# A change to a kernel

A Trainium2 kernel in raw Bass. Each change is traced through the code before it is run; then its result is given, and at the end why.

## The inputs

From the reference program:

~~~python
kernel_name = 'mk_perceiver_d1_seqx_r4_7192e1'
~~~

The reference program's inputs, by name, type and shape:

~~~text
x: float32 [8, 64, 256]
ctx_1024: float32 [8, 1601, 256]
L0_xattn_Wq: float32 [256, 256]
L0_xattn_bq: float32 [256]
L0_xattn_Wk: float32 [256, 256]
L0_xattn_bk: float32 [256]
L0_xattn_Wv: float32 [256, 256]
L0_xattn_bv: float32 [256]
L0_xattn_Wo: float32 [256, 256]
L0_xattn_bo: float32 [256]
L0_attn_Wq: float32 [256, 256]
L0_attn_bq: float32 [256]
L0_attn_Wk: float32 [256, 256]
L0_attn_bk: float32 [256]
L0_attn_Wv: float32 [256, 256]
L0_attn_bv: float32 [256]
L0_ffn_centroids: float32 [8, 256]
L0_ffn_routing_bias: float32 [8]
L0_ffn_Wfc_r: float32 [8, 1024, 256]
L0_ffn_Wproj_r: float32 [8, 256, 1024]
L0_ffn_Wfc_sh: float32 [2, 1024, 256]
L0_ffn_Wproj_sh: float32 [2, 256, 1024]
~~~

## The kernel

This version passes the check below. Parts that the changes do not touch are left out, as marked.

~~~python
from contextlib import ExitStack
import concourse.bass as bass
from concourse import mybir
ALU = mybir.AluOpType
ACT = mybir.ActivationFunctionType
AX_X = mybir.AxisListType.X
F32 = mybir.dt.float32
F32R = mybir.dt.float32r
U32 = mybir.dt.uint32
P = 128
D = 256
C = D // P
B, SQ, KV = 8, 64, 1601
T = B // 2
N = B * SQ
F = 1024
J = F // P
SHARED, ROUTED, TOP = 2, 8, 2
# ... lines 19 to 27 left out
OVER = (TOP * N - ROUTED) // P
SLOTS = ROUTED + OVER
DIRECT = 2
RING = 4
LEAD = 3
HALF = N // 2
UNITS = 2 * SHARED * J
# ... lines 35 to 40 left out
def plan():
    order = []
# ... lines 43 to 55 left out
    order += [("T", t, 0), ("probT", late), ("T", t, 1), ("mixT", c), ("T", t, 2), ("z", late), ("T", t, 3),
# ... lines 57 to 59 left out
              ("W", t, 11, KT), ("lead", 1), ("split", 6), ("probT", c), ("lead", 2), ("split", 7), ("unit", 0),
              ("mixT", t), ("z", c), ("unit", 1),
              ("proj", t), ("norm3", c),
              ("unit", 2), ("norm2", t), ("split", 8), ("unit", 3), ("xn3T", c), ("xn2T", t),
              ("split", 9), ("unit", 4), ("tq", t), ("split", 10), ("unit", 5), ("sc", t), ("split", 11), ("unit", 6),
              ("exp2", t), ("v", t), ("unit", 7), ("split", 12), ("split", 13), ("probT", t), ("route", 0),
# ... lines 66 to 79 stand in the diff
        def sem(name):
            return whole.enter_context(nc.semaphore(name))
        ident = sb("ident", [P, P])
        mask = sb("mask", [P, P])
        neghalf = sb("neghalf", [P, T])
        tri = sb("tri", [P, P])
        ones = sb("ones", [P, P])
# ... lines 87 to 98 stand in the diff
        cq = sb("cq", [P, T])
        stats = sb("stats", [P, T, 6])
        mv = sb("mv", [P, T, 2])
        veps = sb("veps", [P, T])
        rstd = sb("rstd", [P, T])
# ... lines 104 to 116 left out
        idxf = sb("idxf", [P, T, TOP])
        hot = sb("hot", [P, TOP, T, ROUTED])
        gat = sb("gat", [P, TOP, T, ROUTED])
        chosen = sb("chosen", [P, T, ROUTED])
        before = sb("before", [P, T, ROUTED])
        total = sb("total", [P, ROUTED])
        rank = sb("rank", [P, T, ROUTED])
        count = sb("count", [P, ROUTED])
        over = sb("over", [P, 3, ROUTED])
        ones8 = sb("ones8", [P, ROUTED])
        after = sb("after", [P, OVER, ROUTED])
        expert_f = sb("expert_f", [P, SLOTS])
        expert_of = sb("expert_of", [P, SLOTS], U32)
        base = sb("base", [P, 2, ROUTED])
        row = sb("row", [P, T, ROUTED])
        first = sb("first", [P, T, ROUTED])
        rows_of_f = sb("rows_of_f", [P, TOP, T])
        rows_of = sb("rows_of", [P, TOP, T], U32)
        g2 = sb("g2", [P, TOP, T])
        gap = sb("gap", [P, T])
# ... lines 137 to 144 stand in the diff
        with ExitStack() as phase1:
            sb("room_for_expert0", [P, J, STEP_W], F32, phase1)
            ctx, ctxT = [None, None], [None, None]
            for i in range(2):
# ... lines 149 to 156 left out
            wrow = sb("wrow", [P, 2, D + 1], F32, phase1)
            product = sb("product", [P, D], F32, phase1)
            qT = sb("qT", [P, C, N], F32, phase1)
# ... lines 160 to 170 left out
        with ExitStack() as shared_phase:
            raw[0] = sb("raw0", [P, J, STEP_W], F32, shared_phase)
            whi[0] = sb("whi0", [P, J, STEP_W], F32R, shared_phase)
            wlo[0] = sb("wlo0", [P, J, STEP_W], F32R, shared_phase)
            raw[1] = sb("raw1", [P, J, STEP_W], F32, shared_phase)
            whi[1] = sb("whi1", [P, J, STEP_W], F32R, shared_phase)
            wlo[1] = sb("wlo1", [P, J, STEP_W], F32R, shared_phase)
        ring, dhi, dlo = [None] * RING, [None, None], [None, None]
# ... lines 179 to 185 stand in the diff
        ring[1] = sb("ring1", [P, J, STEP_W])
        picked = sb("picked", [P, TOP, T, D])
        y_rows = sb("y_rows", [P, SLOTS, D])
        sb("rest_of_wlo1", [P, (2 * J * STEP_W - TOP * N // P * D) // D - SLOTS, D])
        ring[2] = sb("ring2", [P, J, STEP_W])
        ring[3] = sb("ring3", [P, J, STEP_W])
        dhi[0] = sb("dhi0", [P, J, D], F32R)
        dlo[0] = sb("dlo0", [P, J, D], F32R)
# ... lines 194 to 201 stand in the diff
        PT = 4
        PO = 6
        CHAIN = 7
        def chain_bank(t):
            return CHAIN if t < T - 1 else PT + 1
        V_BANKS = (PT, PT, 3, PT + 1)
        LATE_BANKS = (PO, 3, CHAIN, PT + 1)
        x_in, query_squares_in, squares_in, cols_in, rows_in = (
            sem("x_in"), sem("query_squares_in"), sem("squares_in"), sem("cols_in"), sem("rows_in"))
        ctx_in = [sem("ctx0_in"), sem("ctx1_in")]
# ... lines 212 to 218 stand in the diff
        fold_ps, fold_act, fold_dve = sem("fold_ps"), sem("fold_act"), sem("fold_dve")
        var_ready, rstd_ready = sem("var_ready"), sem("rstd_ready")
        xn1_ready, xT_ps, xT_sb, q_ps, q_sb = (
            sem("xn1_ready"), sem("xT_ps"), sem("xT_sb"), sem("q_ps"), sem("q_sb"))
        scores_ps, nb_ready, exp_done = sem("scores_ps"), sem("nb_ready"), sem("exp_done")
        probT_ps, probT_act, probT_dve = sem("probT_ps"), sem("probT_act"), sem("probT_dve")
        pv_ps, mix_ready, mixT_ps, mixT_sb = sem("pv_ps"), sem("mix_ready"), sem("mixT_ps"), sem("mixT_sb")
        proj_ps, x1_ready, xn2_ready, xn2T_ps, xn2T_sb = (
            sem("proj_ps"), sem("x1_ready"), sem("xn2_ready"), sem("xn2T_ps"), sem("xn2T_sb"))
        tq_ps, tq_sb, c2_sb = sem("tq_ps"), sem("tq_sb"), sem("c2_sb")
        sc2_ps, sm_ready, nb2_ready, prob2_ready = (
            sem("sc2_ps"), sem("sm_ready"), sem("nb2_ready"), sem("prob2_ready"))
        v_ps, v_sb, prob2T_ps, prob2T_sb = sem("v_ps"), sem("v_sb"), sem("prob2T_ps"), sem("prob2T_sb")
        z_ps, x2_ready, xn3_ready, xn3T_ps, xn3T_sb = (
            sem("z_ps"), sem("x2_ready"), sem("xn3_ready"), sem("xn3T_ps"), sem("xn3T_sb"))
        xh_ready, xl_ready = sem("xh_ready"), sem("xl_ready")
        route_ps, rz_ready, sig_ready, gap_ready, tanh_done = (
# ... lines 236 to 243 stand in the diff
        down_ps = sem("down_ps")
        results_zeroed, places_ready, combined_ps = sem("results_zeroed"), sem("places_ready"), sem("combined_ps")
# ... lines 246 to 253 stand in the diff
        y_ready, y_out = sem("y_ready"), sem("y_out")
        H_BANKS = (0, 1, 4)
        SHARED_BANK = 2
        SLOT_OUT_BANKS, SLOT_X_BANK = (4, 6), 5
        ROUTE_BANK, RANK_BANK = 6, 7
        ORDER = plan()
        NORMS = {item: 2 + n for n, item in enumerate(item for item in ORDER if item[0] in ("proj", "z"))}
        def unit_at(n):
            return (n // J) % SHARED, n % J, n // (SHARED * J)
        block = whole.enter_context(nc.Block())
        @block.sync
        def _(sp):
            sp.dma_start(squares[:, 0:2], squares_d[:, 0:2]).then_inc(query_squares_in, 16)
            sp.dma_start(cols[:, :, :], cols_d.rearrange("(c p) n -> p c n", p=P)).then_inc(cols_in, 16)
            def load_ctxT(t):
                if t >= 2:
                    sp.wait_ge(scores_ps, SCH * (t - 1))
                for half, part in enumerate((ctxT_start_d, ctxT_rest_d)):
                    sp.dma_start(ctxT[t % 2][half][:, :, :, :], part[t]).then_inc(ctxT_in[t % 2][half], 16)
            def load_ctx(t):
                if t >= 2:
                    sp.wait_ge(pv_ps, t - 1)
                sp.dma_start(ctx[t % 2][:, :, 0:KT - 1, :], ctx_d[t]).then_inc(ctx_in[t % 2], 16)
                sp.dma_start(ctx[t % 2][0:KREM, :, KT - 1, :], ctx_rest_d[t]).then_inc(ctx_in[t % 2], 16)
            load_ctxT(0)
            sp.dma_start(squares[:, 2:7], squares_d[:, 2:7]).then_inc(squares_in, 16)
            load_ctx(0)
            sp.dma_start(rows[:, :], rows_d.partition_broadcast(P)).then_inc(rows_in, 16)
# ... lines 282 to 285 left out
            load_ctx(T - 1)
            sp.dma_start(raw[0][:, :, :], experts_d[0]).then_inc(raw_in[0], 16)
            sp.wait_ge(pv_ps, T - 1)
            sp.wait_ge(scores_ps, SCH * (T - 1))
# ... lines 290 to 299 stand in the diff
            sp.wait_ge(pv_ps, T)
            load(2, 2)
            load(3, 3)
            sp.wait_ge(wlo_ready, J)
            load(0, 0)
            sp.wait_ge(wlo_ready, 2 * J)
            load(1, 1)
            slots_x = slot_x_d.rearrange("(s p) d -> p s d", p=P)
            def load_rows(b, slot):
# ... lines 309 to 323 stand in the diff
                load(b, expert)
            with sp.Fori(1, SLOTS // RING) as turn:
                for b in range(RING):
                    feed(b, turn * RING + b)
            for b in range(SLOTS % RING):
                feed(b, SLOTS - SLOTS % RING + b)
            sp.wait_ge(y_rows_out, 16 * (SLOTS - DIRECT))
            results = results_d[0:TOP * N].rearrange("(k t p) d -> p k t d", k=TOP, p=P)
            for k in range(TOP):
                sp.dma_start(picked[:, k, :, :], results[:, k, :, :]).then_inc(picked_in[k], 16)
            for half in range(2):
                sp.wait_ge(y_ready, half + 1)
                sp.dma_start(out_d[half * HALF:(half + 1) * HALF, :].rearrange("(t p) d -> p t d", p=P),
                             xs[:, 2 * half:2 * half + 2, :]).then_inc(y_out, 16)
            sp.wait_ge(y_out, 16 * 2)
        @block.gpsimd
        def _(pool):
            own = [0]
            def link(ins):
                own[0] += 1
                ins.then_inc(pool_own, 1)
                pool.wait_ge(pool_own, own[0])
            pool.memset(neghalf[:, :], -0.5).then_inc(consts, 1)
            link(pool.memset(ident[:, :], 0.0))
            pool.affine_select(out=ident[:, :], in_=ident[:, :], compare_op=ALU.not_equal, fill=1.0, base=0,
                               pattern=[[-1, P]], channel_multiplier=1).then_inc(consts, 1)
            pool.memset(ones[:, :], 1.0).then_inc(consts, 1)
            link(pool.memset(mask[:, :], 0.0))
            link(pool.affine_select(out=mask[:, :], in_=mask[:, :], compare_op=ALU.is_ge, fill=MASKED, base=0,
                                    pattern=[[-1, P]], channel_multiplier=1))
            pool.memset(mask[SQ:P, 0:SQ], MASKED).then_inc(consts, 1)
            pool.wait_ge(consts, 4)
# ... lines 356 to 362 stand in the diff
            link(pool.iota(over_no[:, :, :], pattern=[[1, OVER], [0, ROUTED]], base=0, channel_multiplier=0,
# ... lines 364 to 375 stand in the diff
                      allow_small_or_imprecise_dtypes=True).then_inc(consts, 1)
            pool.wait_ge(consts, 7)
            pool.wait_ge(var_ready, 1)
            pool.tensor_tensor(rstd[:, :], veps[:, :], neghalf[:, :], ALU.pow).then_inc(rstd_ready, 1)
            for what, *args in ORDER:
                if what in ("proj", "z"):
                    t, = args
                    pool.wait_ge(var_ready, NORMS[what, t])
                    pool.tensor_tensor(rstd[:, t:t + 1], veps[:, t:t + 1], neghalf[:, t:t + 1], ALU.pow
                                       ).then_inc(rstd_ready, 1)
# ... lines 386 to 420 stand in the diff
                return pe.matmul(out, lhsT, rhs, start=first, stop=last)
            def fold(b, left, right):
                for m in range(C):
                    for k in range(C):
# ... lines 425 to 446 left out
            pe.wait_ge(consts, 7)
            for t in range(T):
                pe.wait_ge(xn1_ready, t + 1)
                for c in range(C):
                    ins = pe.transpose(bank(PT + t // 2, (t % 2) * D + c * P, P),
                                       xn[:, t, c * P:(c + 1) * P], ident[:, :])
# ... lines 453 to 533 left out
            def chain_xn2T(t):
                pe.wait_ge(xn2_ready, t + 1)
                for c in range(C):
                    ins = pe.transpose(bank(chain_bank(t), c * P, P), xn[:, t, c * P:(c + 1) * P], ident[:, :])
# ... lines 538 to 569 left out
            def chain_xn3T(t):
                pe.wait_ge(xn3_ready, t + 1)
# ... lines 572 to 619 left out
            def unit_down(n):
# ... lines 621 to 631 left out
                ins.then_inc(down_ps, 1)
            def unit_hidden(n):
# ... lines 634 to 637 left out
                pe.wait_ge(wlo_ready, J * e + j + 1)
                hidden(n, slice(half * HALF, (half + 1) * HALF))
            def unit(n):
# ... lines 641 to 643 left out
            def slot_rows(b, n):
                pe.wait_ge(xrow_in[b], 16 * n)
                for c in range(C):
                    ins = pe.transpose(bank(SLOT_X_BANK, c * P, P), xrow[:, b, c * P:(c + 1) * P], ident[:, :])
                ins.then_inc(xrowT_ps, 1)
# ... lines 649 to 665 left out
            def slot_down(slot, b, half):
                if half == 0:
                    pe.wait_ge(y_rows_ready, slot + 1)
# ... lines 669 to 675 left out
                if half == 1:
                    ins.then_inc(slot_down_ps, 1)
            def combine(n):
                pe.wait_ge(places_ready, n + 1)
                for part, ready, done in ((last_hi, last_hi_ready, False), (last_lo, last_lo_ready, n == DIRECT - 1)):
                    pe.wait_ge(ready, n + 1)
                    for t in range(T):
# ... lines 683 to 685 left out
                        if part is last_lo and t % 2 == 1:
                            ins.then_inc(combined_ps, 1)
            def slot_step(slot, b, n, last=False):
                slot_hidden(b, 1)
                after, n_after = (b + 1) % RING, n + (b + 1) // RING
                if not last:
                    slot_rows(after, n_after)
                slot_down(slot, b, 0)
# ... lines 694 to 697 left out
                slot_down(slot, b, 1)
            pe.wait_ge(gelu_done, UNITS)
            slot_start(0, 0, 1)
            with pe.Fori(0, SLOTS // RING) as turn:
                for b in range(RING):
                    slot_step(turn * RING + b, b, turn + 1)
            for b in range(SLOTS % RING):
                slot = SLOTS - SLOTS % RING + b
                slot_step(slot, b, SLOTS // RING + 1, last=slot == SLOTS - 1)
            combine(DIRECT - 1)
        @block.scalar
        def _(act):
            act.dma_start(xs[:, :, :], x_d.rearrange("(t p) d -> p t d", p=P)).then_inc(x_in, 16)
# ... lines 711 to 768 left out
            def split(q):
                e, j = q // J, q % J
# ... lines 771 to 774 left out
                if q == J:
                    act.wait_ge(pv_ps, T)
                split_high(j, e % 2)
            def stage(n):
# ... lines 779 to 783 left out
                if n >= LEAD:
                    act.wait_ge(down_ps, n - LEAD + 1)
                act.activation(hhi[:, n % LEAD, :], hraw[:, n % LEAD, :], ACT.Copy).then_inc(hhi_ready, 1)
            def unit(n):
                if n + LEAD < UNITS:
# ... lines 789 to 794 left out
            def gates():
                act.wait_ge(gap_ready, 1)
                act.activation(gap[:, :], gap[:, :], ACT.Tanh, scale=0.5).then_inc(tanh_done, 1)
            def split_down(b, half):
                steps = slice(4 * half, 4 * half + 4)
                act.activation(dhi[b % 2][:, steps, :], ring[b][:, steps, C * P:STEP_W], ACT.Copy
                               ).then_inc(dhi_ready, 1)
            def first_split_down(half):
                act.wait_ge(ring_in[0], 16)
                split_down(0, half)
# ... lines 805 to 811 left out
            mine = {"T": probT_copy, "exp": exps, "xn2T": xn2T_copy, "tq": tq_copy, "exp2": exp2,
                    "probT": prob2T_copy, "xn3T": xn3T_copy, "split": split, "unit": unit,
                    "lead": stage, "sigmoid": route, "gates": gates,
                    "slot_down": first_split_down}
            for what, *args in ORDER:
                if what in mine:
                    mine[what](*args)
            def slot_features(slot, half):
                act.wait_ge(slot_hidden_ps, 2 * slot + half + 1)
                act.activation(slot_h[:, half, :], bank(H_BANKS[half]), ACT.Gelu).then_inc(slot_gelu, 1)
                act.wait_ge(slot_gelu, 2 * slot + half + 1)
                act.activation(slot_hhi[:, half, :], slot_h[:, half, :], ACT.Copy).then_inc(slot_hhi_ready, 1)
# ... lines 824 to 830 stand in the diff
                slot_features(slot, 1)
                if not last:
                    after, n_after = (b + 1) % RING, n + (b + 1) // RING
                    act.wait_ge(ring_in[after], 16 * n_after)
                    split_down(after, 0)
                    slot_features(slot + 1, 0)
                    split_down(after, 1)
            slot_features(0, 0)
            with act.Fori(0, SLOTS // RING) as turn:
                for b in range(RING):
                    slot_step(turn * RING + b, b, turn + 1)
            for b in range(SLOTS % RING):
                slot = SLOTS - SLOTS % RING + b
                slot_step(slot, b, SLOTS // RING + 1, last=slot == SLOTS - 1)
                if b >= SLOTS % RING - DIRECT:
                    last_high(slot - (SLOTS - DIRECT), b)
        @block.vector
        def _(dve):
            own = [0]
            def link(ins):
                own[0] += 1
                ins.then_inc(dve_own, 1)
                dve.wait_ge(dve_own, own[0])
            def stats_of(t):
                link(dve.bn_stats(stats[:, t, :], xs[:, t, :]))
                link(dve.bn_aggr(mv[:, t, :], stats[:, t, :]))
# ... lines 857 to 866 stand in the diff
            for t in range(T):
                ins = dve.bn_stats(stats[:, t, :], xs[:, t, :])
            link(ins)
            for t in range(T):
                ins = dve.bn_aggr(mv[:, t, :], stats[:, t, :])
            link(ins)
            dve.tensor_scalar(veps[:, :], mv[:, :, 1], EPS, None, ALU.add).then_inc(var_ready, 1)
            dve.wait_ge(consts, 7)
            dve.wait_ge(cols_in, 16)
            def spread(n, col):
                for c in range(C):
                    ins = dve.tensor_scalar(bcast[:, n, c, :], ones[:, :], cols[:, c, col:col + 1], None, ALU.mult)
                ins.then_inc(bcast_ready, 1)
# ... lines 880 to 886 stand in the diff
            dve.tensor_scalar(vecs[:, 0:C], bank(1, D + 1, C), SCALE, None, ALU.mult).then_inc(fold_dve, 1)
            dve.wait_ge(fold_dve, 1)
            for t in range(T):
                link(q_dot_bk(cq[:, t:t + 1], t, 0))
            spread(1, XBV)
            spread(2, ABK)
            def max_chunk(t, ch):
                dve.wait_ge(scores_ps, SCH * t + ch + 1)
                ins = dve.tensor_reduce(cmax[:, ch:ch + 1], psum[:, scols(ch)], AX_X, ALU.max)
                if ch == SCH - 1:
                    link(ins)
                    link(dve.tensor_reduce(small[:, 0:1], cmax[:, :], AX_X, ALU.max))
                    link(dve.tensor_tensor(small[:, 1:2], small[:, 0:1], cq[:, t:t + 1], ALU.add))
                    if t >= 1:
                        dve.wait_ge(exp_done, SCH * t)
                    dve.tensor_tensor(nb[:, :], cq[:, t:t + 1], small[:, 1:2], ALU.subtract).then_inc(nb_ready, 1)
# ... lines 903 to 906 left out
            dve.tensor_tensor(mix[:, :], bank(PO, 0, D), rows[:, 0:D], ALU.add).then_inc(fold_dve, 1)
            def bias_folds():
                dve.wait_ge(fold_ps, 6)
                dve.tensor_scalar(vecs[:, C:2 * C], bank(CHAIN, D + 1, C), SCALE, None, ALU.mult).then_inc(fold_dve, 1)
                dve.tensor_scalar(wrow[:, 1, :], bank(CHAIN, 0, D + 1), SCALE, None, ALU.mult).then_inc(fold_dve, 1)
                dve.wait_ge(fold_dve, 2)
                for t in range(T):
                    ins = dve.tensor_tensor(xs[:, t, :], xs[:, t, :], mix[:, :], ALU.add)
# ... lines 915 to 920 left out
            def mix_scale(t):
                dve.wait_ge(exp_done, SCH * (t + 1))
                link(dve.tensor_reduce(small[:, 2:3], lsum[:, t % 2, :], AX_X, ALU.add))
                link(dve.reciprocal(linv[:, 0:1], small[:, 2:3]))
                dve.wait_ge(pv_ps, t + 1)
                dve.tensor_scalar(mix[:, :], bank(PO, 0, D), linv[:, 0:1], None, ALU.mult).then_inc(mix_ready, 1)
# ... lines 927 to 930 left out
            def x1_add(t):
                dve.wait_ge(proj_ps, t + 1)
                dve.tensor_tensor(xs[:, t, :], bank(chain_bank(t), 0, D), xs[:, t, :], ALU.add).then_inc(x1_ready, 1)
# ... lines 934 to 939 left out
            def softmax2(t):
                dve.wait_ge(sc2_ps, t + 1)
                dve.wait_ge(c2_sb, t + 1)
                dve.tensor_tensor(sm[:, :], bank(chain_bank(t), 0, P), mask[:, :], ALU.add).then_inc(sm_ready, 1)
                dve.wait_ge(sm_ready, t + 1)
                link(dve.tensor_reduce(small2[:, 0:1], sm[:, :], AX_X, ALU.max))
                link(dve.tensor_tensor(small2[:, 1:2], small2[:, 0:1], c2[:, :], ALU.add))
                dve.tensor_tensor(nb2[:, :], c2[:, :], small2[:, 1:2], ALU.subtract).then_inc(nb2_ready, 1)
            def v_copy(t):
                dve.wait_ge(v_ps, t + 1)
                dve.tensor_tensor(v2[:, :], bank(V_BANKS[t], 0, D), rows[:, D:2 * D], ALU.add).then_inc(v_sb, 1)
            def x2_add(t):
# ... lines 952 to 954 left out
                dve.scalar_tensor_tensor(xs[:, t, :], bank(LATE_BANKS[t], 0, D), linv[:, 1:2], xs[:, t, :],
                                         ALU.mult, ALU.add).then_inc(x2_ready, 1)
                dve.wait_ge(x2_ready, t + 1)
                stats_of(t)
# ... lines 959 to 965 stand in the diff
                dve.tensor_tensor(xl[:, :, tok], xT[:, :, tok], xh[:, :, tok].bitcast(F32), ALU.subtract
                                  ).then_inc(xl_ready, 1)
            def x1_stats(t):
                x1_add(t)
# ... lines 970 to 974 left out
            def split_low(q, j, w):
                dve.wait_ge(whi_ready, q + 1)
                dve.tensor_tensor(wlo[w][:, j, :], raw[w][:, j, :], whi[w][:, j, :].bitcast(F32), ALU.subtract
                                  ).then_inc(wlo_ready, 1)
            def stage(n):
                dve.wait_ge(hhi_ready, n + 1)
                dve.tensor_tensor(hlo[:, n % LEAD, :], hraw[:, n % LEAD, :], hhi[:, n % LEAD, :].bitcast(F32),
                                  ALU.subtract).then_inc(hlo_ready, 1)
            def unit(n):
                if n + LEAD < UNITS:
                    stage(n + LEAD)
            def route():
# ... lines 987 to 989 left out
                dve.tensor_tensor(rz[:, 1, :, :], z,
                                  rows[:, 2 * D:2 * D + ROUTED].unsqueeze(1).to_broadcast([P, T, ROUTED]),
                                  ALU.add).then_inc(rz_ready, 1)
            def top2():
                dve.wait_ge(sig_ready, 1)
                sgf = sg[:, :, :, :].rearrange("p a t e -> p (a t e)")
                link(dve.tensor_scalar(sgf, sgf, 1.0, None, ALU.add))
# ... lines 997 to 1004 left out
            def mark():
                link(dve.tensor_copy(idxf[:, :, :], idx8[:, :, 0:TOP]))
                for k in range(TOP):
                    ins = dve.tensor_tensor(hot[:, k, :, :], iota8[:, :, :],
                                            idxf[:, :, k:k + 1].to_broadcast([P, T, ROUTED]), ALU.is_equal)
                link(ins)
            def choices():
                link(dve.tensor_tensor(chosen[:, :, :], hot[:, 0, :, :], hot[:, 1, :, :], ALU.add))
                for t in range(1, T):
                    link(dve.tensor_tensor(before[:, t, :], before[:, t - 1, :], chosen[:, t - 1, :], ALU.add))
                dve.tensor_tensor(total[:, :], before[:, T - 1, :], chosen[:, T - 1, :], ALU.add
                                  ).then_inc(chosen_ready, 1)
            def place():
                dve.wait_ge(rank_ps, 1)
                dve.tensor_copy(rank[:, :, :].rearrange("p t e -> p (t e)"), bank(RANK_BANK, 0, T * ROUTED))
                link(dve.tensor_copy(count[:, :], bank(RANK_BANK, T * ROUTED, ROUTED)))
                link(dve.tensor_scalar(over[:, 0, :], count[:, :], P + 0.5, None, ALU.is_gt))
                for most in (2 * P, 3 * P):
                    link(dve.scalar_tensor_tensor(over[:, 0, :], count[:, :], most + 0.5, over[:, 0, :],
                                                  ALU.is_gt, ALU.add))
            def place_experts():
                link(dve.tensor_tensor_scan(over[:, 1, :], ones8[:, :], over[:, 0, :], 0.0, ALU.mult, ALU.add))
                link(dve.tensor_tensor(over[:, 2, :], over[:, 1, :], over[:, 0, :], ALU.subtract))
                link(dve.tensor_scalar(base[:, 0, :], over[:, 2, :], ROUTED - 1.0, float(P), ALU.add, ALU.mult))
                link(dve.tensor_tensor(base[:, 1, :], iota128[:, :], base[:, 0, :], ALU.subtract))
            def place_rows():
                link(dve.tensor_scalar(first[:, :, :], rank[:, :, :], P - 0.5, None, ALU.is_lt))
                link(dve.tensor_tensor(first[:, :, :], first[:, :, :],
                                       base[:, 1, :].unsqueeze(1).to_broadcast([P, T, ROUTED]), ALU.mult))
                link(dve.tensor_tensor(row[:, :, :], rank[:, :, :],
                                       base[:, 0, :].unsqueeze(1).to_broadcast([P, T, ROUTED]), ALU.add))
                link(dve.tensor_tensor(row[:, :, :], row[:, :, :], first[:, :, :], ALU.add))
            def place_tokens():
                for k in range(TOP):
                    ins = dve.tensor_tensor(gat[:, k, :, :], hot[:, k, :, :], row[:, :, :], ALU.mult)
                link(ins)
                link(dve.tensor_reduce(rows_of_f[:, :, :], gat[:, :, :, :], AX_X, ALU.add))
                dve.tensor_copy(rows_of[:, :, :], rows_of_f[:, :, :]).then_inc(rows_of_ready, 1)
            def tables():
                link(dve.tensor_tensor(after[:, :, :], over[:, 1, :].unsqueeze(1).to_broadcast([P, OVER, ROUTED]),
                                       over_no[:, :, :], ALU.is_le))
                link(dve.tensor_reduce(expert_f[:, ROUTED:SLOTS], after[:, :, :], AX_X, ALU.add))
                link(dve.tensor_scalar(expert_f[:, ROUTED:SLOTS], expert_f[:, ROUTED:SLOTS], ROUTED - 1.0, None,
# ... lines 1048 to 1054 stand in the diff
                link(dve.tensor_reduce(g2[:, :, :], gat[:, :, :, :], AX_X, ALU.add))
# ... lines 1056 to 1068 stand in the diff
                dve.tensor_tensor(dlo[b % 2][:, steps, :], ring[b][:, steps, C * P:STEP_W],
                                  dhi[b % 2][:, steps, :].bitcast(F32), ALU.subtract).then_inc(dlo_ready, 1)
            mine = {"T": probT_copy, "bias_folds": bias_folds, "S": max_chunk, "W": weigh, "mixT": mixT_copy, "proj": x1_stats,
                    "norm2": norm2, "norm3": norm3,
                    "tq": c2_dot, "sc": softmax2, "v": v_copy, "z": x2_add, "xn3T": split_x,
                    "split": lambda q: split_low(q, q % J, q // J % 2),
                    "unit": unit, "lead": stage, "sigmoid": route, "top2": top2,
# ... lines 1076 to 1082 stand in the diff
            def low_features(slot, half):
                dve.wait_ge(slot_hhi_ready, 2 * slot + half + 1)
                dve.tensor_tensor(slot_hlo[:, half, :], slot_h[:, half, :], slot_hhi[:, half, :].bitcast(F32),
                                  ALU.subtract).then_inc(slot_hlo_ready, 1)
            def add_picked(k):
                dve.wait_ge(picked_in[k], 16)
                link(dve.tensor_tensor(xs[:, :, :], xs[:, :, :], picked[:, k, :, :], ALU.add))
# ... lines 1090 to 1102 stand in the diff
                    low_features(slot + 1, 0)
                else:
                    for k in range(TOP):
                        add_picked(k)
                if direct is not None:
# ... lines 1108 to 1114 stand in the diff
                                      ALU.mult).then_inc(y_rows_ready, 1)
                if not last:
                    split_down(slot + 1, (b + 1) % RING, 1)
            dve.memset(c2[:, :], 0.0).then_inc(y_rows_ready, 2)
            low_features(0, 0)
            with dve.Fori(0, SLOTS // RING) as turn:
                for b in range(RING):
                    slot_step(turn * RING + b, b)
            for b in range(SLOTS % RING):
                slot = SLOTS - SLOTS % RING + b
                slot_step(slot, b, slot - (SLOTS - DIRECT) if slot >= SLOTS - DIRECT else None)
            for half in range(2):
                dve.wait_ge(combined_ps, 2 * (DIRECT - 1) + half + 1)
                flat = xs[:, 2 * half:2 * half + 2, :].rearrange("p t d -> p (t d)")
                dve.tensor_tensor(flat, bank(SHARED_BANK + half), flat, ALU.add).then_inc(y_ready, 1)
def kernel(**inputs):
    import numpy as np
    import concourse.bacc as bacc
    from concourse import mybir as mb
    from concourse.bass_utils import run_bass_kernel_spmd
    a = {k: np.asarray(v) for k, v in inputs.items()}
    def up(w):
        return w.reshape(-1, J, P, C, P).transpose(0, 4, 1, 3, 2).reshape(-1, P, J, C * P)
    def down(w):
        return w.reshape(-1, D, J, P).transpose(0, 3, 2, 1)
# ... lines 1140 to 1143 left out
    squares = np.concatenate([squares, beside[:, :, None]], axis=2)
    ctx = a["ctx_1024"].reshape(T, 2, KV, D)
    whole = (KT - 1) * P
    ctxT = ctx.reshape(T, 2, KV, C, P).transpose(0, 4, 1, 3, 2)
    arrays = {
        "x_in_dram": a["x"].reshape(N, D),
# ... lines 1150 to 1158 left out
        "experts_dram": np.concatenate([
            np.concatenate([up(a["L0_ffn_Wfc_sh"]), down(a["L0_ffn_Wproj_sh"])], axis=3),
            np.concatenate([up(a["L0_ffn_Wfc_r"]), down(a["L0_ffn_Wproj_r"])], axis=3)]),
    }
    arrays = {k: np.ascontiguousarray(v) for k, v in arrays.items()}
# ... lines 1164 to 1172 stand in the diff
~~~

## The check

Each version is built for the chip and then run in the instruction-level simulator with its race detector on. The run must end, and the outputs must be finite and agree with the reference within bounds. A version can fail by a data race, a semaphore race, a deadlock, NaN or inf, wrong values, a read of memory that it has not written, or a refusal by the build. The simulator fills memory that was never written with NaN and refuses most reads of bytes that still belong to an earlier tile. The race detector takes semaphore waits and drains, with what follows from them, as order. Queue order serves between TensorE's matmuls and transposes, except in the row-tile case below; on another engine it does not order a compute instruction's write after an earlier compute instruction's read, whatever the distance. It also counts as data races, when nothing orders them, two engines on one PSUM bank and 32-partition quadrant, reads included; two matmuls from different row tiles of one tiling mode into one bank and quadrant; and two Pool instructions in which different Q7 cores both read or both write the same 16 partitions, the cores being counted from each operand's start partition. A wait on an engine's compute instruction covers its earlier compute instructions. Most reads of SBUF or PSUM bytes last written under another tensor's name are refused, padding included.

## Change 1, to the kernel above

~~~diff
--- before.py
+++ after.py
@@ -66,14 +66,14 @@
               ("unit", 8), ("split", 14), ("z", t), ("route", 1), ("unit", 9), ("norm3", t), ("split", 15),
               ("route", 2), ("unit", 10), ("xn3T", t), ("unit", 11), ("route", 3), ("sigmoid", ),
               ("top2", ), ("indices", ),
-              ("unit", 12), ("hot", ), ("choices", ), ("unit", 13), ("unit", 14), ("unit", 15), ("rank", ),
+              ("unit", 12), ("hot", ), ("choices", ), ("gap", ), ("unit", 13), ("unit", 14), ("unit", 15), ("gates", ), ("rank", ),
               ("place", ), ("place_experts", ), ("unit", 16), ("place_rows", ), ("place_tokens", ),
-              ("unit", 17), ("tables", ), ("unit", 18), ("gap", ), ("unit", 19), ("gates", ), ("unit", 20),
+              ("unit", 17), ("tables", ), ("unit", 18), ("unit", 19), ("unit", 20),
               ("unit", 21), ("unit", 22), ("unit", 23)]
     order += [("unit", 24), ("slot_down", 0), ("unit", 25), ("unit", 26), ("slot_down", 1), ("unit", 27),
               ("unit", 28), ("unit", 29), ("unit", 30), ("unit", 31), ("slot_rows", )]
     return order
-def build(nc, x_d, ctx_d, ctx_rest_d, ctxT_start_d, ctxT_rest_d, squares_d, cols_d, rows_d, experts_d, out_d, slot_x_d, notes_d, results_d):
+def build(nc, x_d, ctx_d, ctx_rest_d, ctxT_start_d, ctxT_rest_d, squares_d, cols_d, rows_d, experts_d, out_d, slot_x_d, results_d):
     with ExitStack() as whole:
         def sb(name, shape, dt=F32, stack=whole):
             return stack.enter_context(nc.sbuf_tensor(name, shape, dt))
@@ -87,12 +87,12 @@
         iota8 = sb("iota8", [P, T, ROUTED])
         iota128 = sb("iota128", [P, ROUTED])
         over_no = sb("over_no", [P, OVER, ROUTED])
-        zeros = sb("zeros", [P, D])
+        empty_row = sb("empty_row", [P, D + 2])
         cols = sb("cols", [P, C, NCOLS])
         rows = sb("rows", [P, 2 * D + ROUTED])
         vecs = sb("vecs", [P, 2 * C])
         xs = sb("xs", [P, T, D])
-        xn = sb("xn", [P, T, D])
+        xn = sb("xn", [P, T, D + 2])
         xT = sb("xT", [P, C, N])
         xh = sb("xh", [P, C, N], F32R)
         xl = sb("xl", [P, C, N], F32R)
@@ -137,8 +137,6 @@
         hraw = sb("hraw", [P, LEAD, HALF])
         hhi = sb("hhi", [P, LEAD, HALF], F32R)
         hlo = sb("hlo", [P, LEAD, HALF], F32R)
-        notes = sb("notes", [P, TOP, T, 2])
-        blank_notes = sb("blank_notes", [P, SLOTS, 2])
         slot_notes = sb("slot_notes", [P, SLOTS, 2])
         result_row = sb("result_row", [P, SLOTS], U32)
         token_of = sb("token_of", [P, 2, DIRECT])
@@ -179,7 +177,8 @@
         ring[0] = sb("ring0", [P, J, STEP_W])
         dhi[1] = sb("dhi1", [P, J, D], F32R)
         dlo[1] = sb("dlo1", [P, J, D], F32R)
-        xrow = sb("xrow", [P, RING, D])
+        last_hi = sb("last_hi", [P, DIRECT, D], F32R)
+        last_lo = sb("last_lo", [P, DIRECT, D], F32R)
         slot_h = sb("slot_h", [P, 2, BANK])
         slot_hhi = sb("slot_hhi", [P, 2, BANK], F32R)
         slot_hlo = sb("slot_hlo", [P, 2, BANK], F32R)
@@ -194,8 +193,8 @@
         xrowT = sb("xrowT", [P, C, P])
         token_no = sb("token_no", [P, N])
         places = sb("places", [P, DIRECT, N], F32R)
-        last_hi = sb("last_hi", [P, DIRECT, D], F32R)
-        last_lo = sb("last_lo", [P, DIRECT, D], F32R)
+        xrow = sb("xrow", [P, RING, D + 2])
+        second = sb("second", [P, T, D + 2])
         psum = whole.enter_context(nc.psum_tensor("psum", [P, 8 * BANK], F32))
         def bank(b, lo=0, n=BANK):
             return psum[:, b * BANK + lo:b * BANK + lo + n]
@@ -212,7 +211,7 @@
         ctxT_in = [[sem("ctxT0_start_in"), sem("ctxT0_rest_in")], [sem("ctxT1_start_in"), sem("ctxT1_rest_in")]]
         raw_in = [sem("raw0_in"), sem("raw1_in")]
         ring_in = [sem(f"ring{b}_in") for b in range(RING)]
-        xrow_in, notes_in = [sem(f"xrow{b}_in") for b in range(RING)], sem("notes_in")
+        xrow_in = [sem(f"xrow{b}_in") for b in range(RING)]
         consts = sem("consts")
         pool_own, dve_own = sem("pool_own"), sem("dve_own")
         bcast_ready, warm_ready = sem("bcast_ready"), sem("warm_ready")
@@ -236,8 +235,8 @@
             sem("route_ps"), sem("rz_ready"), sem("sig_ready"), sem("gap_ready"), sem("tanh_done"))
         chosen_ready, rank_ps, expert_ready, rows_of_ready = (
             sem("chosen_ready"), sem("rank_ps"), sem("expert_ready"), sem("rows_of_ready"))
-        slots_zeroed, notes_blank, scattered, notes_ready, noted = (
-            sem("slots_zeroed"), sem("notes_blank"), sem("scattered"), sem("notes_ready"), sem("noted"))
+        slots_zeroed, scattered, second_ready, notes_ready, noted = (
+            sem("slots_zeroed"), sem("scattered"), sem("second_ready"), sem("notes_ready"), sem("noted"))
         whi_ready, wlo_ready = sem("whi_ready"), sem("wlo_ready")
         hidden_ps, gelu_done, hhi_ready, hlo_ready = (
             sem("hidden_ps"), sem("gelu_done"), sem("hhi_ready"), sem("hlo_ready"))
@@ -246,8 +245,8 @@
         last_hi_ready, last_lo_ready = sem("last_hi_ready"), sem("last_lo_ready")
         xrowT_ps, xrowT_sb, slot_hidden_ps, slot_gelu = (
             sem("xrowT_ps"), sem("xrowT_sb"), sem("slot_hidden_ps"), sem("slot_gelu"))
-        slot_down_ps, result_row_ready, y_rows_ready, y_rows_out = (
-            sem("slot_down_ps"), sem("result_row_ready"), sem("y_rows_ready"), sem("y_rows_out"))
+        slot_down_ps, y_rows_ready, y_rows_out = (
+            sem("slot_down_ps"), sem("y_rows_ready"), sem("y_rows_out"))
         slot_hhi_ready, slot_hlo_ready, dhi_ready, dlo_ready = (
             sem("slot_hhi_ready"), sem("slot_hlo_ready"), sem("dhi_ready"), sem("dlo_ready"))
         picked_in = [sem(f"picked{k}_in") for k in range(TOP)]
@@ -290,10 +289,9 @@
             sp.dma_start(raw[1][:, :, :], experts_d[1]).then_inc(raw_in[1], 16)
             sp.wait_ge(consts, 7)
             sp.dma_start(slot_x_d.rearrange("(s p) d -> p s d", p=P),
-                         zeros[:, :].unsqueeze(1).to_broadcast([P, SLOTS, D])).then_inc(slots_zeroed, 16)
-            sp.dma_start(notes_d.rearrange("(s p) n -> p s n", p=P), blank_notes[:, :, :]).then_inc(notes_blank, 16)
+                         empty_row[:, :].unsqueeze(1).to_broadcast([P, SLOTS, D + 2])).then_inc(slots_zeroed, 16)
             sp.dma_start(results_d[0:TOP * N].rearrange("(s p) d -> p s d", p=P),
-                         zeros[:, :].unsqueeze(1).to_broadcast([P, TOP * T, D])).then_inc(results_zeroed, 16)
+                         empty_row[:, 0:D].unsqueeze(1).to_broadcast([P, TOP * T, D])).then_inc(results_zeroed, 16)
             def load(b, expert):
                 sp.dma_start(ring[b][:, :, :], experts_d[bass.ds(expert + SHARED, 1)].rearrange("e p j w -> p (e j) w")
                              ).then_inc(ring_in[b], 16)
@@ -309,15 +307,12 @@
                 sp.dma_start(xrow[:, b, :], slots_x[:, bass.ds(slot, 1), :].rearrange("p s d -> p (s d)")
                              ).then_inc(xrow_in[b], 16)
             sp.wait_ge(scattered, 16 * TOP * T)
-            sp.wait_ge(down_ps, UNITS - J)
             for b in range(RING):
                 load_rows(b, b)
-            sp.wait_ge(noted, 16 * TOP * T)
-            sp.dma_start(slot_notes[:, :, :], notes_d.rearrange("(s p) n -> p s n", p=P)).then_inc(notes_in, 16)
             sp.wait_ge(expert_ready, 1)
             def feed(b, slot):
                 expert = sp.value_load(expert_of[0:1, bass.ds(slot, 1)], min_val=0, max_val=ROUTED - 1)
-                sp.wait_ge(xrowT_ps, slot - RING + 1)
+                sp.wait_ge(noted, slot - RING + 1)
                 load_rows(b, slot)
                 sp.wait_ge(slot_hidden_ps, 2 * (slot - RING) + 2)
                 sp.wait_ge(dlo_ready, 2 * (slot - RING) + 2)
@@ -356,7 +351,9 @@
             link(pool.memset(tri[:, :], 1.0))
             pool.affine_select(out=tri[:, :], in_=tri[:, :], compare_op=ALU.is_ge, fill=0.0, base=-1,
                                pattern=[[1, P]], channel_multiplier=-1).then_inc(consts, 1)
-            pool.memset(zeros[:, :], 0.0).then_inc(consts, 1)
+            link(pool.memset(empty_row[:, :], 0.0))
+            pool.iota(empty_row[:, D:D + 1], pattern=[[0, 1]], base=TOP * N, channel_multiplier=1,
+                      allow_small_or_imprecise_dtypes=True).then_inc(consts, 1)
             pool.wait_ge(consts, 6)
             link(pool.iota(iota128[:, :], pattern=[[P, ROUTED]], base=0, channel_multiplier=0,
                            allow_small_or_imprecise_dtypes=True))
@@ -364,12 +361,8 @@
                            allow_small_or_imprecise_dtypes=True))
             link(pool.iota(expert_f[:, :], pattern=[[1, SLOTS]], base=0, channel_multiplier=0,
                            allow_small_or_imprecise_dtypes=True))
-            link(pool.memset(blank_notes[:, :, :], 0.0))
-            link(pool.iota(blank_notes[:, :, 0], pattern=[[P, SLOTS]], base=TOP * N, channel_multiplier=1,
+            link(pool.iota(xn[:, :, D], pattern=[[P, T]], base=0, channel_multiplier=1,
                            allow_small_or_imprecise_dtypes=True))
-            for k in range(TOP):
-                link(pool.iota(notes[:, k, :, 0], pattern=[[P, T]], base=k * N, channel_multiplier=1,
-                               allow_small_or_imprecise_dtypes=True))
             link(pool.memset(before[:, 0, :], 0.0))
             link(pool.memset(ones8[:, :], 1.0))
             pool.iota(iota8[:, :, :], pattern=[[0, T], [1, ROUTED]], base=0, channel_multiplier=0,
@@ -386,35 +379,41 @@
             pool.wait_ge(probT_ps, TG * T)
             link(pool.iota(token_no[:, :], pattern=[[1, N]], base=0, channel_multiplier=0,
                            allow_small_or_imprecise_dtypes=True))
+            pool.iota(second[:, :, D], pattern=[[P, T]], base=N, channel_multiplier=1,
+                      allow_small_or_imprecise_dtypes=True).then_inc(second_ready, 1)
+            for t in range(T):
+                pool.wait_ge(xn3_ready, t + 1)
+                pool.tensor_copy(second[:, t, 0:D], xn[:, t, 0:D]).then_inc(second_ready, 1)
             pool.wait_ge(slots_zeroed, 16)
             pool.wait_ge(rows_of_ready, 1)
-            for k in range(TOP):
+            pool.wait_ge(notes_ready, 1)
+            pool.wait_ge(second_ready, T + 1)
+            for k, rows_k in enumerate((xn, second)):
                 for t in range(T):
                     pool.indirect_dma_start(out=slot_x_d,
                                             out_offset=bass.IndirectOffsetOnAxis(ap=rows_of[:, k, t:t + 1], axis=0),
-                                            in_=xn[:, t, :], in_offset=None).then_inc(scattered, 16)
-            pool.wait_ge(notes_blank, 16)
-            pool.wait_ge(notes_ready, 1)
-            for k in range(TOP):
-                for t in range(T):
-                    pool.indirect_dma_start(out=notes_d,
-                                            out_offset=bass.IndirectOffsetOnAxis(ap=rows_of[:, k, t:t + 1], axis=0),
-                                            in_=notes[:, k, t, :], in_offset=None).then_inc(noted, 16)
-            pool.wait_ge(notes_in, 16)
-            pool.tensor_copy(result_row[:, :], slot_notes[:, :, 0]).then_inc(result_row_ready, 1)
-            pool.wait_ge(result_row_ready, 1)
-            ids = slot_notes[:, SLOTS - DIRECT:SLOTS, 0]
-            link(pool.tensor_scalar(token_of[:, 0, :], ids, N - 0.5, float(N), ALU.is_gt, ALU.mult))
-            link(pool.tensor_tensor(token_of[:, 1, :], ids, token_of[:, 0, :], ALU.subtract))
-            for n in range(DIRECT):
+                                            in_=rows_k[:, t, :], in_offset=None).then_inc(scattered, 16)
+            def place_last(n):
+                slot = SLOTS - DIRECT + n
+                pool.wait_ge(noted, slot + 1)
+                number = slot_notes[:, slot, 0:1]
+                link(pool.tensor_scalar(token_of[:, 0, n:n + 1], number, N - 0.5, float(N), ALU.is_gt, ALU.mult))
+                link(pool.tensor_tensor(token_of[:, 1, n:n + 1], number, token_of[:, 0, n:n + 1], ALU.subtract))
                 pool.tensor_scalar(places[:, n, :], token_no[:, :], token_of[:, 1, n:n + 1], None, ALU.is_equal
                                    ).then_inc(places_ready, 1)
             pool.wait_ge(results_zeroed, 16)
             for slot in range(SLOTS - DIRECT):
+                if slot == SLOTS - DIRECT - 1:
+                    place_last(0)
+                pool.wait_ge(noted, slot + 1)
+                link(pool.tensor_copy(result_row[:, slot:slot + 1], slot_notes[:, slot, 0:1]))
                 pool.wait_ge(y_rows_ready, slot + 3)
+                if slot >= 1:
+                    pool.wait_ge(y_rows_out, 16 * slot)
                 pool.indirect_dma_start(out=results_d,
                                         out_offset=bass.IndirectOffsetOnAxis(ap=result_row[:, slot:slot + 1], axis=0),
                                         in_=y_rows[:, slot, :], in_offset=None).then_inc(y_rows_out, 16)
+            place_last(1)
         @block.tensor
         def _(pe):
             def mm(out, lhsT, rhs, first, last):
@@ -824,7 +823,7 @@
             def last_high(n, b):
                 slot = SLOTS - DIRECT + n
                 act.wait_ge(slot_down_ps, slot + 1)
-                act.wait_ge(notes_in, 16)
+                act.wait_ge(noted, slot + 1)
                 act.activation(last_hi[:, n, :], bank(SLOT_OUT_BANKS[b % 2], 0, D), ACT.Copy,
                                scale=slot_notes[:, slot, 1:2]).then_inc(last_hi_ready, 1)
             def slot_step(slot, b, n, last=False):
@@ -857,10 +856,10 @@
                 dve.tensor_scalar(veps[:, t:t + 1], mv[:, t, 1:2], EPS, None, ALU.add).then_inc(var_ready, 1)
             def norm(t, ready):
                 dve.wait_ge(rstd_ready, ready)
-                return dve.tensor_scalar(xn[:, t, :], xs[:, t, :], mv[:, t, 0:1], rstd[:, t:t + 1],
+                return dve.tensor_scalar(xn[:, t, 0:D], xs[:, t, :], mv[:, t, 0:1], rstd[:, t:t + 1],
                                          ALU.subtract, ALU.mult)
             def q_dot_bk(out, t, attention):
-                return dve.tensor_tensor_reduce(product[:, :], xn[:, t, :], wrow[:, attention, 0:D], 1.0,
+                return dve.tensor_tensor_reduce(product[:, :], xn[:, t, 0:D], wrow[:, attention, 0:D], 1.0,
                                                 wrow[:, attention, D:D + 1], ALU.mult, ALU.add, out)
             dve.memset(sm[:, :], 0.0).then_inc(warm_ready, 1)
             dve.wait_ge(x_in, 16)
@@ -880,7 +879,7 @@
             spread(0, XBK)
             dve.wait_ge(rstd_ready, 1)
             for t in range(T):
-                dve.tensor_scalar(xn[:, t, :], xs[:, t, :], mv[:, t, 0:1], rstd[:, t:t + 1],
+                dve.tensor_scalar(xn[:, t, 0:D], xs[:, t, :], mv[:, t, 0:1], rstd[:, t:t + 1],
                                   ALU.subtract, ALU.mult).then_inc(xn1_ready, 1)
             dve.wait_ge(fold_ps, 2)
             dve.tensor_scalar(wrow[:, 0, :], bank(1, 0, D + 1), SCALE, None, ALU.mult)
@@ -959,7 +958,7 @@
             def norm3(t):
                 norm(t, NORMS["z", t]).then_inc(xn3_ready, 1)
                 dve.wait_ge(xn3_ready, t + 1)
-                link(dve.tensor_tensor(xs[:, t, :], xs[:, t, :], xn[:, t, :], ALU.add))
+                link(dve.tensor_tensor(xs[:, t, :], xs[:, t, :], xn[:, t, 0:D], ALU.add))
             def split_x(t):
                 tok = slice(t * P, (t + 1) * P)
                 dve.wait_ge(xh_ready, t + 1)
@@ -1048,7 +1047,6 @@
                                        ALU.min))
                 dve.tensor_copy(expert_of[:, :], expert_f[:, :]).then_inc(expert_ready, 1)
             def gap_of():
-                dve.wait_ge(rows_of_ready, 1)
                 for k in range(TOP):
                     ins = dve.tensor_tensor(gat[:, k, :, :], hot[:, k, :, :], sg[:, 0, :, :], ALU.mult)
                 link(ins)
@@ -1056,13 +1054,15 @@
                 dve.tensor_tensor(gap[:, :], g2[:, 0, :], g2[:, 1, :], ALU.subtract).then_inc(gap_ready, 1)
             def gates():
                 dve.wait_ge(tanh_done, 1)
-                for k in range(TOP):
-                    ins = dve.tensor_scalar(notes[:, k, :, 1], gap[:, :], 0.5 - k, 0.5, ALU.mult, ALU.add)
+                for k, rows_k in enumerate((xn, second)):
+                    ins = dve.tensor_scalar(rows_k[:, :, D + 1], gap[:, :], 0.5 - k, 0.5, ALU.mult, ALU.add)
                 ins.then_inc(notes_ready, 1)
-            def rows_copy(n):
-                dve.wait_ge(xrowT_ps, n)
+            def rows_copy(slot, b):
+                dve.wait_ge(xrowT_ps, slot + 1)
                 dve.tensor_copy(xrowT[:, :, :].rearrange("p c n -> p (c n)"), bank(SLOT_X_BANK, 0, D)
                                 ).then_inc(xrowT_sb, 1)
+                dve.tensor_copy(slot_notes[:, bass.ds(slot, 1), :].rearrange("p s n -> p (s n)"), xrow[:, b, D:D + 2]
+                                ).then_inc(noted, 1)
             def split_down(slot, b, half):
                 steps = slice(4 * half, 4 * half + 4)
                 dve.wait_ge(dhi_ready, 2 * slot + half + 1)
@@ -1076,7 +1076,7 @@
                     "indices": indices, "hot": mark, "choices": choices, "place": place,
                     "place_experts": place_experts, "place_rows": place_rows, "place_tokens": place_tokens,
                     "tables": tables, "gap": gap_of, "gates": gates,
-                    "slot_rows": lambda: rows_copy(1), "slot_down": lambda half: split_down(0, 0, half)}
+                    "slot_rows": lambda: rows_copy(0, 0), "slot_down": lambda half: split_down(0, 0, half)}
             for what, *args in ORDER:
                 if what in mine:
                     mine[what](*args)
@@ -1090,13 +1090,14 @@
             def last_low(n, b):
                 slot = SLOTS - DIRECT + n
                 dve.wait_ge(last_hi_ready, n + 1)
+                dve.wait_ge(noted, slot + 1)
                 dve.scalar_tensor_tensor(last_lo[:, n, :], bank(SLOT_OUT_BANKS[b % 2], 0, D), slot_notes[:, slot, 1:2],
                                          last_hi[:, n, :].bitcast(F32), ALU.mult, ALU.subtract
                                          ).then_inc(last_lo_ready, 1)
             def slot_step(slot, b, direct=None):
                 last = direct == DIRECT - 1
                 if not last:
-                    rows_copy(slot + 2)
+                    rows_copy(slot + 1, (b + 1) % RING)
                 low_features(slot, 1)
                 if not last:
                     split_down(slot + 1, (b + 1) % RING, 0)
@@ -1108,7 +1109,7 @@
                     last_low(direct, b)
                 else:
                     dve.wait_ge(slot_down_ps, slot + 1)
-                    dve.wait_ge(notes_in, 16)
+                    dve.wait_ge(noted, slot + 1)
                     dve.tensor_scalar(y_rows[:, bass.ds(slot, 1), :].rearrange("p s d -> p (s d)"),
                                       bank(SLOT_OUT_BANKS[b % 2], 0, D),
                                       slot_notes[:, bass.ds(slot, 1), 1:2].rearrange("p s n -> p (s n)"), None,
@@ -1164,9 +1165,8 @@
     nc = bacc.Bacc("TRN2", target_bir_lowering=False, num_devices=1)
     args = [nc.dram_tensor(k, v.shape, mb.dt.from_np(v.dtype), kind="ExternalInput").ap() for k, v in arrays.items()]
     out = nc.dram_tensor("out_dram", (N, D), mb.dt.float32, kind="ExternalOutput").ap()
-    slot_x = nc.dram_tensor("slot_x_dram", (SLOTS * P, D), mb.dt.float32, kind="Internal").ap()
-    notes = nc.dram_tensor("notes_dram", (SLOTS * P, 2), mb.dt.float32, kind="Internal").ap()
+    slot_x = nc.dram_tensor("slot_x_dram", (SLOTS * P, D + 2), mb.dt.float32, kind="Internal").ap()
     results = nc.dram_tensor("results_dram", (TOP * N + SLOTS * P, D), mb.dt.float32, kind="Internal").ap()
-    build(nc, *args, out, slot_x, notes, results)
+    build(nc, *args, out, slot_x, results)
     r = run_bass_kernel_spmd(nc, [arrays], core_ids=[0])
     return r.results[0]["out_dram"].reshape(B, SQ, D)
~~~

### Trace

**Step 1, the hunks in order.**
- ORDER: `("gap", )` moves to just after `("choices", )`, and `("gates", )` to after unit 15, before `("rank", )`.
- `build` and `kernel` drop `notes_d`; `slot_x_d` rows become D+2 = 258 wide.
- `zeros` [P, 256] becomes `empty_row` [P, 258]; `xn` becomes [P, 4, 258]; `notes` and `blank_notes` go.
- `last_hi` and `last_lo` move to where `xrow` stood; `xrow` (now 258 wide) and a new `second` stand at the end.
- Semaphores: `notes_in`, `notes_blank` and `result_row_ready` go; `second_ready` is new; `noted` is now counted by DVE, one per slot.
- SP: zeroing from `empty_row`; the `down_ps` wait goes; `feed` waits on `noted`.
- Pool: constants, `second`, wide scatters, `place_last`, a per-slot `result_row`, serial result scatters.
- ACT `last_high`, DVE `norm`, `gap_of`, `gates`, `rows_copy`, `last_low` and `slot_step` follow.

Constants: T=4, N=512, OVER=(1024-8)//128=7, SLOTS=15, DIRECT=2, so slots 13 and 14 are direct.

**Step 2, space and overlay.** C*P+D = 512 gives a 16 KiB ring tile. `last_hi` plus `last_lo` take 2+2 KiB, exactly the 4 KiB that `xrow` held beside three 4 KiB slot tiles, so ring1 still begins where raw1 did. At the end 4096 bytes go and 2*4128 = 8256 come, a growth of about 4 KiB. The total cannot be formed: lines 104 to 116 are left out.

**Step 3, does the early write of `second` hit live phase-1 bytes?** `second` starts roughly 155 KiB above the phase base; what phase 1 holds there is left out. Its first writer is Pool's iota after `pool.wait_ge(probT_ps, TG * T)`. That wait alone would leave the last PV and mixT reads open. But Pool has already finished its ORDER loop, which waits on `var_ready` up to `NORMS["z", 3]`. That value comes from `stats_of(3)` in `x2_add(3)`, behind `proj`, `mixT` and PV of every tile. All attention work is therefore ordered before the iota.

**Step 4, `xrow` and the lost `down_ps` wait.** That wait protected wlo0 bytes, and `xrow` no longer lies there. The new `xrow` loads wait for `scattered` at 16*8 = 128, which follows `second_ready` and so Step 3's chain. The new tenants of wlo0's start are written by `last_high` after `slot_down_ps` ≥ 14; the Trainium skill says matmuls complete in program order, so the shared units' reads are done. `last_low` waits on `last_hi_ready`, so it is later still.

**Step 5, moved `gap` and `gates`.** `gap_of` reads `hot` and `sg`. `mark` ends in `link(ins)`, and its wait covers earlier DVE instructions, sigmoid adjustments included. `gat` is filled, linked and reduced into `g2` under `link`; only later does `place_tokens` overwrite `gat`. The dropped `rows_of_ready` wait guarded the reverse order of those two users, which no longer exists.
Can the engines wait in a circle? DVE does gap, units 13 to 15, gates. ACT does units 13 to 15, then Tanh after `gap_ready`, which DVE signals before unit 13. ACT's stage(18) needs `down_ps` ≥ 16, hence unit 15's low half, supplied by DVE's unit 12. PE's rank needs only earlier DVE work. No circle.

**Step 6, the bytes of the wide rows.** `xn[:, :, D]` gets t*128+p from a linked Pool iota before `consts` 7. `xn[:, :, D + 1]` gets the gate from DVE. Columns 0 to 255 come from `norm`. `second` gets column D with base 512, four copies each after `xn3_ready` t+1, and column D+1 from `gates`. Increments of `second_ready` are 1+4 = 5, and the scatter waits for T+1 = 5 and for `notes_ready`, which sits on the second gate write and covers the first. The written columns are disjoint, so Pool and DVE may overlap. No later norm rewrites `xn`.
`empty_row` is memset under link, then column D gets 1024+p; `consts` still reaches 6 and then 7.

**Step 7, one slot's notes.** `rows_copy(slot, b)` waits `xrowT_ps` ≥ slot+1. PE waited on `xrow_in[b]` before transposing, so DVE sees the landed row. It copies `xrow[:, b, D:D + 2]` to the slot's pair and raises `noted` to slot+1.
First: `rows_copy(0, 0)` gives 1. In step 0 `rows_copy(1, 1)` gives 2. In step 7, `rows_copy(8, 0)` waits for 9. In step 13, `rows_copy(14, 2)` gives 15; step 14 is last and adds none.
`feed` for slot 4 waits `noted` ≥ 1 before reloading `xrow[:, 0]`; that covers both DVE's note read and, through `xrowT_ps`, PE's transposes. For slot 14 the value is 11, which is slot 10 in buffer 2, the right one.
Readers of `slot_notes` on DVE, ACT and Pool each wait `noted` ≥ slot+1.

**Step 8, do result scatters collide?** Every empty row now names 1024+p, the same for every slot. Within one DMA the indices differ by partition. Across DMAs, slot s waits `y_rows_out` ≥ 16*s, all earlier increments, so no two are in flight; the Trainium skill asks for just this completion wait. The highest index, 1151, is below 1024+1920. SP's final 16*13 = 208 matches 13 scatters. `y_rows_ready` is 2 plus one per slot, so slot+3 means row `slot` is written. `result_row` is copied under link before its DMA.

**Step 9, `place_last` and progress.** Before scatter 12, `place_last(0)` waits `noted` ≥ 14, raised at the head of DVE's step 12, needing only SP's load of slot 13 and PE's transpose; neither waits on Pool's scatters. After scatter 12, `place_last(1)` waits for 15, raised in step 13. DVE's step 14 waits in `add_picked` for SP, which waits for 208, which waits for scatter 12, whose row is finished in step 12. PE's combine waits on `places_ready` 1 and 2, raised by these calls. The call of combine for slot 13 is in left-out lines, inside the PE's steps, and place 0 depends on nothing beyond DVE's step 12.
Values: a second-choice number 512+tok has 512 subtracted; an empty 1024+p becomes 512+p, matches no token, and carries gate 0.

**Step 10, legality.** Pool's new operands are all SBUF. DVE's note copy is [P, 2] to [P, 2], with `bass.ds` used as for `y_rows`. The `build` arguments match in number and order.

**Step 11, weighing.** No fault was found. The riskiest access is the early iota into `second` over phase-1 memory, closed by `pool.wait_ge(var_ready, NORMS[what, t])` in the preceding loop. Next is the shared dump row, closed by `pool.wait_ge(y_rows_out, 16 * slot)`. Doubt remains over the unseen space total and hidden lines; the forecast is a pass.

Verdict before the run: it passes the check (chance of passing: 83 in 100).

### Result

The version passed the check. It also gave the right result on a Trainium2 chip.

## Why change 1 passed

A near version failed with a data race:

~~~text
RaceCondition: Single-core race (core 0)
WRITE(results_dram) without proper synchronization with prior op WRITE(results_dram) that updates y_rows_out to 32, but this WRITE only waited on y_rows_out >= 0. Both are SDMA packets (numbered per (queue, engine) ring, over the whole run, in the order their producers registered them): prior is packet #9 on SWDGE queue 0 (qPoolDynamic) engine 8; current is packet #12 on SWDGE queue 0 (qPoolDynamic) engine 8: same ring (engine 8), but no packet from #9 up to (not including) #12 carries DMB or WB, and a bit on the later packet itself orders nothing before it. Remedy: DMB or WB on the earlier pa [cut]
[cut]
~~~

From that version to this one:

~~~diff
--- before.py
+++ after.py
@@ -409,4 +409,6 @@
                 link(pool.tensor_copy(result_row[:, slot:slot + 1], slot_notes[:, slot, 0:1]))
                 pool.wait_ge(y_rows_ready, slot + 3)
+                if slot >= 1:
+                    pool.wait_ge(y_rows_out, 16 * slot)
                 pool.indirect_dma_start(out=results_d,
                                         out_offset=bass.IndirectOffsetOnAxis(ap=result_row[:, slot:slot + 1], axis=0),
~~~

The easiest place to break was the result scatter. After the change an empty row's number comes from `empty_row[:, D:D + 1]`, an iota of `base=TOP * N` plus the partition, so it is 1024+p whatever the slot. The removed `blank_notes` iota carried `pattern=[[P, SLOTS]]`, which gave each slot its own dump rows. Now empty rows in the same partition of two slots go to one row of `results_d`.

The line that keeps this right is `pool.wait_ge(y_rows_out, 16 * slot)`: scatter s is issued only after all s earlier scatters have posted their 16. The near version lacks exactly that wait. Its message names a write of `results_dram` against the prior write "that updates y_rows_out to 32", with the later one having waited for `y_rows_out >= 0`. The prior is thus the second scatter (slot 1); the later one is a scatter after it, whose slot the printed part of the message does not name.

The rule is the Trainium skill's DMA page: two DMAs on one engine and queue are not ordered, and the full completion count is what orders them. The message agrees, since it reports the same ring yet a race. The passing kernel before the change needed no such wait because its numbers differed from slot to slot.

The trace in hindsight. Step 8 decided it: it saw that the dump rows are "the same for every slot" and closed that with `y_rows_out` ≥ 16*s, the line the near version lacks. Its counts hold: 13 scatters, 208, highest index 1151 below 2944.

Step 11 ranked this second, behind the early iota into `second`.

Step 2's space total, step 3's phase-1 layout and step 9's place of the first combine rested on left-out lines; the passing run settles all three for the simulator, and the right chip result shows that the build fits.

To carry over. When a change makes several indirect scatters share destination rows that were distinct before, check that each scatter waits for the full completion count of the earlier ones; one queue does not order their writes.
